# A change to a kernel

A Trainium2 kernel in raw Bass for eight cores. Each change is traced through the code before it is run; then its result is given, and at the end why.

## The inputs

From the reference program:

~~~python
kernel_name = 'mk_cond_seq_d2_seqx_r4_c5be8f'
~~~

The reference program's inputs, by name, type and shape, before any split over the cores:

~~~text
x: float32 [64, 64, 256]
cond_256: float32 [64, 64]
L0_cond_norm_w: float32 [256, 64]
L0_cond_up_w: float32 [2048, 256]
L0_cond_down_w: float32 [256, 1024]
L1_cond_Wd: float32 [128, 256]
L1_cond_bd: float32 [128]
L1_cond_Wu: float32 [256, 128]
L1_cond_bu: float32 [256]
L1_cond_Wdd: float32 [32768, 64]
L1_cond_bdd: float32 [32768]
L1_cond_Wdu: float32 [32768, 64]
L1_cond_bdu: float32 [32768]
~~~

## The kernel

This version passes the check below.

~~~python
from contextlib import ExitStack
import concourse.bass as bass
from concourse import mybir
from concourse.alu_op_type import AluOpType as ALU
ACT = mybir.ActivationFunctionType
AX = mybir.AxisListType
F32 = mybir.dt.float32
F32R = mybir.dt.float32r
BF16 = mybir.dt.bfloat16
CORES = 8
P = 128
BATCH, SEQ, D, C = 64, 64, 256, 64
FF, BN = 1024, 128
LOCAL = BATCH // CORES
TOKENS = LOCAL * SEQ
TILES = TOKENS // P
K = D // P
PER = P // SEQ
FC = FF // P
HALF = FF // 2
PIECES = 4
STEPS = 16
CHUNKS = 2 * BN // STEPS
DOWN_CHUNKS = CHUNKS // 2
SLOTS = 7
COLS = K * LOCAL
TILE = 32
BESIDE = P // TILE
COPIES = 3
GROUPS = ((0, 64), (64, 112), (112, P))
LOW_ON_GPSIMD = ((0, 1),)
LOW_ON_VECTOR = ((0, 0), (1, 0), (1, 1), (2, 0), (2, 1), (3, 0), (3, 1))
ROUND = 12582912.0
QMAX = 127.0
DELTA = 0.1
EPS = 1e-6
TINY = 1e-5
WARM = (4, 6, 2)
KEEP_WARM = (8, 2)
LAST_PIECES = ((0, 8), (8, 4), (12, 4))
PORTIONS = [(c, 0, STEPS) for c in range(CHUNKS - 1)] + [(CHUNKS - 1, first, steps) for first, steps in LAST_PIECES]
assert C * K == P and P * K == D and COLS <= TILE and STEPS * TILE <= HALF
def portions_until(matrix, end):
    return sum(matrix * BN <= c * STEPS + first < matrix * BN + end for c, first, _ in PORTIONS)
def build(nc, x_rows, cond_norm, up_w, down_w, gen_w, shared_rows, up_bias, out):
    with ExitStack() as ctx:
        def sb(name, shape, dt=F32):
            return ctx.enter_context(nc.sbuf_tensor(name, shape, dt))
        def sem(name):
            return ctx.enter_context(nc.semaphore(name))
        x_in = sb("x_in", [P, TILES, D])
        cond_norm_sb = sb("cond_norm_sb", [P, LOCAL + D])
        cond, norm = cond_norm_sb[:, 0:LOCAL], cond_norm_sb[0:C, LOCAL:LOCAL + D]
        cond_blocks = sb("cond_blocks", [P, TILE])
        scale_t = sb("scale_t", [P, K, LOCAL])
        up_hi = sb("up_hi", [P, PIECES, K, HALF], F32R)
        up_lo = sb("up_lo", [P, PIECES, K, HALF], F32R)
        down_q = sb("down_q", [P, FC, D], BF16)
        h_all = sb("h_all", [P, TILES, K, P])
        h_hi = sb("h_hi", [P, TILES, K, P], F32R)
        h_lo = sb("h_lo", [P, TILES, K, P], F32R)
        gelu = sb("gelu", [P, 2, HALF])
        hid = sb("hid", [P, 2, FF])
        quant = sb("quant", [P, 2, FF], BF16)
        quant_t = sb("quant_t", [P, 2, FC, P], BF16)
        meansq = sb("meansq", [P, TILES])
        rms = sb("rms", [P, 5, TILES])
        peak = sb("peak", [P, TILES, 4])
        factor = sb("factor", [P, TILES])
        numbers = sb("numbers", [P, 4])
        weight_sum = sb("weight_sum", [P, 3])
        ident = sb("ident", [P, P])
        ident_b = sb("ident_b", [P, P], BF16)
        ones = sb("ones", [P, P])
        x1 = sb("x1", [P, TILES, D])
        x1_t = sb("x1_t", [P, TILES, K, P])
        columns = sb("columns", [P, COPIES, HALF])
        chunk = sb("chunk", [P, SLOTS, STEPS, P])
        base = sb("base", [P, 2, K, P])
        shared_sb = sb("shared_sb", [P, 4 * D + 1])
        down_bias = shared_sb[:, 4 * D:4 * D + 1]
        up_bias_row = sb("up_bias_row", [1, D])
        up_bias_sb = sb("up_bias_sb", [P, D])
        with ExitStack() as start:
            up_raw = start.enter_context(nc.sbuf_tensor("up_raw", [P, PIECES, K, HALF], F32))
            down_raw = start.enter_context(nc.sbuf_tensor("down_raw", [P, FC, D], F32))
            down_size = start.enter_context(nc.sbuf_tensor("down_size", [P, FC, D], BF16))
            square = start.enter_context(nc.sbuf_tensor("square", [P, D], F32))
        w1 = sb("w1", [P, 2, LOCAL, K, P])
        x1_biased = sb("x1_biased", [P, TILES, D])
        out_sb = sb("out_sb", [P, TILES * D])
        down_relu = sb("down_relu", [P, TOKENS])
        banks = [ctx.enter_context(nc.psum_tensor(f"bank{i}", [P, HALF], F32)) for i in range(4)]
        bank_t = ctx.enter_context(nc.psum_tensor("bank_t", [P, FC, P], BF16))
        bank_y = ctx.enter_context(nc.psum_tensor("bank_y", [P, HALF], F32))
        bank_g = [ctx.enter_context(nc.psum_tensor(f"bank_g{i}", [P, HALF], F32)) for i in range(2)]
        gate_ps, val_ps = [banks[0], banks[2]], [banks[1], banks[3]]
        y_ps, x1_t_ps = [bank[:, 0:D] for bank in (bank_y, *banks[1:4])], bank_y[:, D:2 * D]
        x_t_ps = [bank[:, 0:D] for bank in (*bank_g, *banks[2:4])]
        up_bias_ps = banks[0][:, 0:D]
        down_ps, up_ps = banks[0], banks[1:4]
        cond_norm_in, x_here, down_in, shared_in, up_bias_in = (
            sem(n) for n in ("cond_norm_in", "x_here", "down_in", "shared_in", "up_bias_in"))
        up_in = [sem(f"up_in{n}") for n in range(PIECES)]
        chunk_here = [sem(f"chunk_here{s}") for s in range(SLOTS)]
        last_here = [sem(f"last_here{n}") for n in range(len(LAST_PIECES))]
        cleared, cond_cleared, identf_made, identity_made, ones_made, numbers_made, table_loaded = (
            sem(n) for n in ("cleared", "cond_cleared", "identf_made", "identity_made", "ones_made",
                             "numbers_made", "table_loaded"))
        cond_placed, scale_ready, scale_made = sem("cond_placed"), sem("scale_ready"), sem("scale_made")
        up_hi_made, up_lo_gpsimd, up_lo_vector = sem("up_hi_made"), sem("up_lo_gpsimd"), sem("up_lo_vector")
        weights_summed, weights_total, weight_steps, down_q_made = (
            sem(n) for n in ("weights_summed", "weights_total", "weight_steps", "down_q_made"))
        base_made, up_bias_spread, up_bias_made = (sem(n) for n in ("base_made", "up_bias_spread", "up_bias_made"))
        x_turned, h_scaled, h_hi_made, h_split = (sem(n) for n in ("x_turned", "h_scaled", "h_hi_made", "h_split"))
        squared, rms_steps = sem("squared"), sem("rms_steps")
        gate_ready, val_ready, gelu_done, hid_made = (
            sem(n) for n in ("gate_ready", "val_ready", "gelu_done", "hid_made"))
        peak_steps, hid_rounded, quant_made, quant_turned, quant_copied = (
            sem(n) for n in ("peak_steps", "hid_rounded", "quant_made", "quant_turned", "quant_copied"))
        factor_made, y_ready, x1_made, x1_turned, x1_copied, x1_biased_made = (
            sem(n) for n in ("factor_made", "y_ready", "x1_made", "x1_turned", "x1_copied", "x1_biased_made"))
        portion_made, portion_turned = sem("portion_made"), sem("portion_turned")
        w1_made = [sem(f"w1_{name}_made") for name in ("down", "up")]
        down_ready, relu_done, up_ready, out_made = (
            sem(n) for n in ("down_ready", "relu_done", "up_ready", "out_made"))
        out_stored = [sem(f"out_stored{g}") for g in range(len(GROUPS))]
        RMS_STEPS, PEAK_STEPS = 7, 4
        block = ctx.enter_context(nc.Block())
        def out_cols(g):
            a, b = GROUPS[g]
            return slice(TILES * K * a, TILES * K * b)
        def low_up_block(engine, n, k, made):
            engine.wait_ge(up_hi_made, n * K + k + 1)
            engine.tensor_tensor(up_lo[:, n, k, :], up_raw[:, n, k, :], up_hi[:, n, k, :].bitcast(F32),
                                 ALU.subtract).then_inc(made, 1)
        def place_portion(engine, q):
            c, step, steps = PORTIONS[q]
            matrix, first = c // DOWN_CHUNKS, c % DOWN_CHUNKS * STEPS + step
            cols = slice(first, first + steps)
            made = columns[:, q % COPIES, 0:steps * TILE].rearrange("p (n m) -> p n m", m=TILE)[:, :, 0:COLS]
            shared = base[:, matrix, :, cols].unsqueeze(1).to_broadcast([P, LOCAL, K, steps])
            engine.wait_ge(base_made, 1)
            engine.wait_ge(portion_turned, q + 1)
            engine.tensor_tensor(w1[:, matrix, :, :, cols], made.rearrange("p n (k b) -> p b k n", k=K), shared, ALU.add
                                 ).then_inc(w1_made[matrix], 1)
        @block.sync
        def _(sp):
            def load_up(n):
                sp.dma_start(up_raw[:, n], up_w[n]).then_inc(up_in[n], 16)
            def load_chunk(c):
                slot = c % SLOTS
                if c >= SLOTS:
                    sp.wait_ge(portion_made, c - SLOTS + 1)
                if c < CHUNKS - 1:
                    sp.dma_start(chunk[:, slot], gen_w[c]).then_inc(chunk_here[slot], 16)
                    return
                for (first, steps), here in zip(LAST_PIECES, last_here):
                    piece = slice(first, first + steps)
                    sp.dma_start(chunk[:, slot, piece, :], gen_w[c][:, piece, :]).then_inc(here, 16)
            sp.dma_start(cond_norm_sb[:], cond_norm).then_inc(cond_norm_in, 16)
            load_up(0)
            sp.dma_start(x_in[:], x_rows).then_inc(x_here, 16)
            for n in range(1, PIECES):
                load_up(n)
            load_chunk(0)
            load_chunk(1)
            sp.dma_start(shared_sb[:], shared_rows).then_inc(shared_in, 16)
            sp.dma_start(up_bias_row[:], up_bias).then_inc(up_bias_in, 16)
            sp.dma_start(down_raw[:], down_w).then_inc(down_in, 16)
            for c in range(2, CHUNKS):
                load_chunk(c)
            for g in range(len(GROUPS)):
                sp.wait_ge(out_made, g + 1)
                sp.dma_start(out[:, out_cols(g)], out_sb[:, out_cols(g)]).then_inc(out_stored[g], 16)
            for stored in out_stored:
                sp.wait_ge(stored, 16)
        @block.gpsimd
        def _(pool):
            pool.memset(ones[:], 1.0).then_inc(ones_made, 1)
            minus_half, eps, one_half, magic = (numbers[:, n:n + 1] for n in range(4))
            for place, value in ((minus_half, -0.5), (eps, EPS), (one_half, 1.5), (magic, ROUND)):
                pool.memset(place, value).then_inc(numbers_made, 1)
            pool.memset(ident[:], 0.0).then_inc(cleared, 1)
            pool.wait_ge(cleared, 1)
            pool.affine_select(out=ident[:], in_=ident[:], compare_op=ALU.not_equal, fill=1.0, base=0,
                               pattern=[[-1, P]], channel_multiplier=1).then_inc(identf_made, 1)
            pool.wait_ge(identf_made, 1)
            pool.tensor_copy(ident_b[:], ident[:]).then_inc(identity_made, 1)
            for n, k in LOW_ON_GPSIMD:
                low_up_block(pool, n, k, up_lo_gpsimd)
            v, guess, sq, fix, r = (rms[:, n, :] for n in range(5))
            of_tiles = lambda number: number.to_broadcast([P, TILES])
            pool.wait_ge(numbers_made, 3)
            pool.wait_ge(squared, TILES)
            for n, (result, one, other, op) in enumerate((
                    (v, meansq[:], of_tiles(eps), ALU.add), (guess, v, of_tiles(minus_half), ALU.pow),
                    (sq, guess, guess, ALU.mult), (sq, sq, v, ALU.mult), (fix, sq, of_tiles(minus_half), ALU.mult),
                    (fix, fix, of_tiles(one_half), ALU.add), (r, guess, fix, ALU.mult))):
                if n:
                    pool.wait_ge(rms_steps, n)
                pool.tensor_tensor(result, one, other, op).then_inc(rms_steps, 1)
            for q in range(DOWN_CHUNKS):
                place_portion(pool, q)
            pool.wait_ge(up_bias_made, 1)
            for t in range(TILES):
                pool.wait_ge(x1_made, t + 1)
                pool.tensor_tensor(x1_biased[:, t, :], x1[:, t, :], up_bias_sb[:], ALU.add).then_inc(x1_biased_made, 1)
        @block.scalar
        def _(act):
            def high_up(n):
                act.wait_ge(up_in[n], 16)
                for k in range(K):
                    act.copy(up_hi[:, n, k, :], up_raw[:, n, k, :]).then_inc(up_hi_made, 1)
            def mean_squares(t):
                act.wait_ge(x_here, 16)
                if t:
                    act.wait_ge(squared, t)
                act.activation(square[:], x_in[:, t, :], ACT.Square, scale=D ** -0.5,
                               accum_out=meansq[:, t:t + 1]).then_inc(squared, 1)
            def gelu_half(t, half):
                act.wait_ge(gate_ready, t * 2 + half + 1)
                act.wait_ge(rms_steps, RMS_STEPS)
                if t:
                    act.wait_ge(hid_made, t * 2 + half - 1)
                act.activation(gelu[:, half, :], gate_ps[half][:], ACT.Gelu, scale=rms[:, 4, t:t + 1]
                               ).then_inc(gelu_done, 1)
            def copy_quant(t):
                act.wait_ge(quant_turned, t + 1)
                if t >= 2:
                    act.wait_ge(y_ready, t - 1)
                for n in range(2):
                    blocks = slice(n * FC // 2, (n + 1) * FC // 2)
                    act.copy(quant_t[:, t % 2, blocks, :], bank_t[:, blocks, :]).then_inc(quant_copied, 1)
            def copy_x1(t):
                act.wait_ge(x1_turned, t + 1)
                act.copy(x1_t[:, t].rearrange("p k c -> p (k c)"), x1_t_ps).then_inc(x1_copied, 1)
            def high_h(t):
                act.wait_ge(h_scaled, t + 1)
                act.copy(h_hi[:, t], h_all[:, t]).then_inc(h_hi_made, 1)
            def round_hid(t):
                values = hid[:, t % 2]
                act.wait_ge(peak_steps, (t + 1) * PEAK_STEPS)
                act.activation(values, values, ACT.Identity, scale=peak[:, t, 3:4], bias=magic
                               ).then_inc(hid_rounded, 1)
            magic = numbers[:, 3:4]
            w = down_raw[:].rearrange("p c d -> p (c d)")
            act.wait_ge(numbers_made, 4)
            act.activation(weight_sum[:, 1:2], numbers[:, 0:1], ACT.Gelu).then_inc(table_loaded, 1)
            high_up(0)
            mean_squares(0)
            mean_squares(1)
            high_h(0)
            high_h(1)
            high_up(1)
            mean_squares(2)
            mean_squares(3)
            high_up(2)
            high_up(3)
            gelu_half(0, 0)
            high_h(2)
            gelu_half(0, 1)
            high_h(3)
            gelu_half(1, 0)
            round_hid(0)
            gelu_half(1, 1)
            copy_quant(0)
            gelu_half(2, 0)
            act.wait_ge(down_in, 16)
            act.activation(down_size[:], down_raw[:], ACT.Abs, accum_out=weight_sum[:, 0:1]).then_inc(weights_summed, 1)
            round_hid(1)
            gelu_half(2, 1)
            act.wait_ge(weight_steps, 2)
            act.activation(w, w, ACT.Identity, scale=weight_sum[:, 2:3], bias=magic).then_inc(weight_steps, 1)
            copy_quant(1)
            gelu_half(3, 0)
            round_hid(2)
            gelu_half(3, 1)
            copy_quant(2)
            round_hid(3)
            copy_x1(0)
            copy_x1(1)
            copy_quant(3)
            copy_x1(2)
            copy_x1(3)
            act.wait_ge(up_bias_spread, 1)
            act.copy(up_bias_sb[:], up_bias_ps).then_inc(up_bias_made, 1)
            act.wait_ge(shared_in, 16)
            act.wait_ge(down_ready, 1)
            act.activation(down_relu[:], down_ps[:], ACT.Relu, bias=down_bias).then_inc(relu_done, 1)
        @block.vector
        def _(dve):
            def place_cond():
                dve.memset(cond_blocks[:], 0.0).then_inc(cond_cleared, 1)
                dve.wait_ge(cond_norm_in, 16)
                dve.wait_ge(cond_cleared, 1)
                for k in range(K):
                    rows = slice(k * C, (k + 1) * C)
                    dve.tensor_scalar(cond_blocks[rows, k * LOCAL:(k + 1) * LOCAL], cond[rows, :], DELTA, None,
                                      ALU.mult).then_inc(cond_placed, 1)
            def make_base():
                dve.wait_ge(shared_in, 16)
                dve.scalar_tensor_tensor(out=base[:].rearrange("p m k c -> p (m k c)"), in0=shared_sb[:, 2 * D:4 * D],
                                         scalar=DELTA, in1=shared_sb[:, 0:2 * D], op0=ALU.mult, op1=ALU.add
                                         ).then_inc(base_made, 1)
            def make_scale():
                dve.wait_ge(scale_ready, 1)
                dve.tensor_scalar(scale_t[:].rearrange("p k b -> p (k b)"), bank_y[:, 0:K * LOCAL], 1.0, None,
                                  ALU.add).then_inc(scale_made, 1)
                dve.wait_ge(scale_made, 1)
            def scale_x(t):
                dve.wait_ge(x_turned, t + 1)
                dve.tensor_tensor(h_all[:, t].rearrange("p k (b l) -> p k b l", b=PER),
                                  x_t_ps[t].rearrange("p (k b l) -> p k b l", k=K, b=PER),
                                  scale_t[:, :, t * PER:(t + 1) * PER].unsqueeze(3).to_broadcast([P, K, PER, SEQ]),
                                  ALU.mult).then_inc(h_scaled, 1)
            def low_h(t):
                dve.wait_ge(h_hi_made, t + 1)
                dve.tensor_tensor(h_lo[:, t], h_all[:, t], h_hi[:, t].bitcast(F32), ALU.subtract).then_inc(h_split, 1)
            def gate(t, half):
                dve.wait_ge(gelu_done, t * 2 + half + 1)
                dve.wait_ge(val_ready, t * 2 + half + 1)
                if t >= 2:
                    dve.wait_ge(quant_made, t - 1)
                dve.tensor_tensor(hid[:, t % 2, half * HALF:(half + 1) * HALF], gelu[:, half, :], val_ps[half][:],
                                  ALU.mult).then_inc(hid_made, 1)
            def quantise(t):
                top, clipped, inverse, scale = (peak[:, t, n:n + 1] for n in range(4))
                values, r, done = hid[:, t % 2], rms[:, 4, t:t + 1], t * PEAK_STEPS
                dve.wait_ge(hid_made, t * 2 + 2)
                dve.tensor_reduce(top, values, AX.X, ALU.max, apply_absolute_value=True).then_inc(peak_steps, 1)
                dve.wait_ge(rms_steps, RMS_STEPS)
                dve.wait_ge(peak_steps, done + 1)
                dve.tensor_scalar(clipped, top, r, TINY, ALU.mult, ALU.max).then_inc(peak_steps, 1)
                dve.wait_ge(peak_steps, done + 2)
                dve.reciprocal(inverse, clipped).then_inc(peak_steps, 1)
                dve.wait_ge(peak_steps, done + 3)
                dve.tensor_scalar(scale, inverse, r, QMAX, ALU.mult, ALU.mult).then_inc(peak_steps, 1)
            def clip(t):
                values = hid[:, t % 2]
                dve.wait_ge(hid_rounded, t + 1)
                if t >= 2:
                    dve.wait_ge(quant_turned, t - 1)
                dve.tensor_scalar(quant[:, t % 2], values, ROUND, QMAX, ALU.subtract, ALU.min).then_inc(quant_made, 1)
            def weight_scale():
                mean, inverse = (weight_sum[:, n:n + 1] for n in (1, 2))
                dve.wait_ge(table_loaded, 1)
                dve.wait_ge(weights_total, 1)
                dve.tensor_scalar(mean, bank_y[:, 0:1], 1.0 / (D * FF), TINY, ALU.mult, ALU.max
                                  ).then_inc(weight_steps, 1)
                dve.wait_ge(weight_steps, 1)
                dve.reciprocal(inverse, mean).then_inc(weight_steps, 1)
            def clip_weights():
                w, w_q = (tensor[:].rearrange("p c d -> p (c d)") for tensor in (down_raw, down_q))
                dve.wait_ge(weight_steps, 3)
                dve.tensor_scalar(w_q, w, ROUND, 1.0, ALU.subtract, ALU.min).then_inc(weight_steps, 1)
                dve.wait_ge(weight_steps, 4)
                dve.tensor_scalar(w_q, w_q, -1.0, None, ALU.max).then_inc(down_q_made, 1)
            def residual(t):
                dve.wait_ge(peak_steps, t * PEAK_STEPS + 2)
                dve.tensor_scalar(factor[:, t:t + 1], peak[:, t, 1:2], weight_sum[:, 1:2], 1.0 / QMAX,
                                  ALU.mult, ALU.mult).then_inc(factor_made, 1)
                dve.wait_ge(factor_made, t + 1)
                dve.wait_ge(x_here, 16)
                dve.wait_ge(y_ready, t + 1)
                dve.scalar_tensor_tensor(out=x1[:, t, :], in0=y_ps[t], scalar=factor[:, t:t + 1], in1=x_in[:, t, :],
                                         op0=ALU.mult, op1=ALU.add).then_inc(x1_made, 1)
            def turn_portion(q):
                cols = slice(0, PORTIONS[q][2] * TILE)
                dve.wait_ge(portion_made, q + 1)
                if q >= COPIES:
                    matrix, n = divmod(q - COPIES, DOWN_CHUNKS)
                    dve.wait_ge(w1_made[matrix], n + 1)
                dve.transpose(columns[:, q % COPIES, cols], bank_g[q % 2][:, cols]).then_inc(portion_turned, 1)
            def finish(g):
                a, b = GROUPS[g]
                dve.wait_ge(x1_biased_made, TILES)
                dve.wait_ge(up_ready, g + 1)
                dve.tensor_tensor(out_sb[:, out_cols(g)].rearrange("p (t k c) -> p t k c", t=TILES, k=K),
                                  up_ps[g][:, 0:TILES * K * (b - a)].rearrange("p (t k c) -> p t k c", t=TILES, k=K),
                                  x1_biased[:].rearrange("p t (k c) -> p t k c", k=K)[:, :, :, a:b],
                                  ALU.add).then_inc(out_made, 1)
            place_cond()
            make_scale()
            low_up_block(dve, *LOW_ON_VECTOR[0], up_lo_vector)
            scale_x(0)
            scale_x(1)
            low_h(0)
            scale_x(2)
            low_h(1)
            scale_x(3)
            for n, k in LOW_ON_VECTOR[1:]:
                low_up_block(dve, n, k, up_lo_vector)
            gate(0, 0)
            low_h(2)
            low_h(3)
            gate(0, 1)
            quantise(0)
            turn_portion(0)
            gate(1, 0)
            make_base()
            clip(0)
            gate(1, 1)
            quantise(1)
            turn_portion(1)
            gate(2, 0)
            weight_scale()
            clip(1)
            turn_portion(2)
            gate(2, 1)
            quantise(2)
            turn_portion(3)
            clip_weights()
            gate(3, 0)
            clip(2)
            turn_portion(4)
            gate(3, 1)
            quantise(3)
            residual(0)
            residual(1)
            turn_portion(5)
            clip(3)
            turn_portion(6)
            residual(2)
            turn_portion(7)
            residual(3)
            for q in range(DOWN_CHUNKS, 13):
                turn_portion(q)
                place_portion(dve, q)
            finish(0)
            turn_portion(13)
            place_portion(dve, 13)
            turn_portion(14)
            turn_portion(15)
            place_portion(dve, 14)
            turn_portion(16)
            place_portion(dve, 15)
            turn_portion(17)
            place_portion(dve, 16)
            place_portion(dve, 17)
            finish(1)
            finish(2)
        @block.tensor
        def _(pe):
            def up_product(t, half):
                for n, (bank, ready, used) in enumerate(((gate_ps[half], gate_ready, gelu_done),
                                                         (val_ps[half], val_ready, hid_made))):
                    piece = 2 * half + n
                    pe.wait_ge(h_split, t + 1)
                    if t:
                        pe.wait_ge(used, t * 2 + half - 1)
                    for k in range(K):
                        if t == 0 and (piece, k) in LOW_ON_GPSIMD:
                            pe.wait_ge(up_lo_gpsimd, LOW_ON_GPSIMD.index((piece, k)) + 1)
                        elif t == 0:
                            pe.wait_ge(up_lo_vector, LOW_ON_VECTOR.index((piece, k)) + 1)
                        hi, lo = h_hi[:, t, k, :], h_lo[:, t, k, :]
                        pe.matmul(bank[:], lo, up_hi[:, piece, k, :], start=(k == 0), stop=False)
                        pe.matmul(bank[:], hi, up_lo[:, piece, k, :], start=False, stop=False)
                        last = pe.matmul(bank[:], hi, up_hi[:, piece, k, :], start=False, stop=(k == K - 1))
                    last.then_inc(ready, 1)
            def turn_x(t):
                for k in range(K):
                    cols = slice(k * P, (k + 1) * P)
                    last = pe.transpose(x_t_ps[t][:, cols], x_in[:, t, cols], ident[:])
                last.then_inc(x_turned, 1)
            def turn_quant(t):
                pe.wait_ge(quant_made, t + 1)
                if t:
                    pe.wait_ge(quant_copied, t * 2)
                for c in range(FC):
                    last = pe.transpose(bank_t[:, c, :], quant[:, t % 2, c * P:(c + 1) * P], ident_b[:])
                last.then_inc(quant_turned, 1)
            def down_project(t):
                if t:
                    pe.wait_ge(gelu_done, 2 * TILES)
                    pe.wait_ge(hid_made, 2 * TILES)
                for c in range(FC):
                    if c % (FC // 2) == 0:
                        pe.wait_ge(quant_copied, t * 2 + 1 + c // (FC // 2))
                    last = pe.matmul(y_ps[t], quant_t[:, t % 2, c, :], down_q[:, c, :], start=(c == 0), stop=(c == FC - 1))
                last.then_inc(y_ready, 1)
            def turn_x1(t):
                pe.wait_ge(x1_made, t + 1)
                if t:
                    pe.wait_ge(x1_copied, t)
                for k in range(K):
                    last = pe.transpose(x1_t_ps[:, k * P:(k + 1) * P], x1[:, t, k * P:(k + 1) * P], ident[:])
                last.then_inc(x1_turned, 1)
            def make_portion(q):
                c, first, steps = PORTIONS[q]
                slot = c % SLOTS
                if c < CHUNKS - 1:
                    pe.wait_ge(chunk_here[slot], 16 * (c // SLOTS + 1))
                else:
                    pe.wait_ge(last_here[LAST_PIECES.index((first, steps))], 16)
                if q >= 2:
                    pe.wait_ge(portion_turned, q - 1)
                for n in range(BESIDE):
                    own = slice(n * TILE, (n + 1) * TILE)
                    last = pe.matmul(bank_g[q % 2][own, 0:steps * TILE], cond_blocks[:],
                                     chunk[:, slot, first:first + steps, own], start=True, stop=True,
                                     tile_position=(0, n * TILE))
                last.then_inc(portion_made, 1)
            def adapter_down():
                pe.wait_ge(w1_made[0], portions_until(0, BN))
                pe.wait_ge(x1_copied, TILES)
                pe.wait_ge(up_bias_made, 1)
                for b in range(LOCAL):
                    t, tokens = b // PER, slice(b % PER * SEQ, (b % PER + 1) * SEQ)
                    for k in range(K):
                        last = pe.matmul(down_ps[:, b * SEQ:(b + 1) * SEQ], w1[:, 0, b, k, :], x1_t[:, t, k, tokens],
                                         start=(k == 0), stop=(k == K - 1))
                last.then_inc(down_ready, 1)
            def adapter_up(g):
                first, end = GROUPS[g]
                cols = K * (end - first)
                pe.wait_ge(relu_done, 1)
                pe.wait_ge(x1_made, TILES)
                pe.wait_ge(w1_made[1], portions_until(1, end))
                for b in range(LOCAL):
                    t, rows = b // PER, slice(b % PER * SEQ, (b % PER + 1) * SEQ)
                    last = pe.matmul(up_ps[g][rows, t * cols:(t + 1) * cols], down_relu[:, b * SEQ:(b + 1) * SEQ],
                                     w1[:, 1, b, :, first:end], start=True, stop=True)
                last.then_inc(up_ready, 1)
            def warm(products):
                for _ in range(products):
                    pe.matmul(banks[0][:, 0:P], ones[:], ones[:], start=True, stop=True)
            pe.wait_ge(ones_made, 1)
            warm(WARM[0])
            pe.wait_ge(cond_norm_in, 16)
            for k in range(K):
                last = pe.matmul(bank_y[:, k * LOCAL:(k + 1) * LOCAL], norm[:, k * P:(k + 1) * P], cond[0:C, :],
                                 start=True, stop=True)
            last.then_inc(scale_ready, 1)
            warm(WARM[1])
            pe.wait_ge(identf_made, 1)
            pe.wait_ge(x_here, 16)
            for t in range(TILES):
                turn_x(t)
            warm(WARM[2])
            up_product(0, 0)
            pe.wait_ge(h_scaled, TILES)
            up_product(0, 1)
            pe.wait_ge(cond_placed, K)
            make_portion(0)
            up_product(1, 0)
            pe.wait_ge(identity_made, 1)
            up_product(1, 1)
            make_portion(1)
            turn_quant(0)
            up_product(2, 0)
            make_portion(2)
            pe.wait_ge(weights_summed, 1)
            pe.wait_ge(scale_made, 1)
            pe.matmul(bank_y[:, 0:1], ones[:], weight_sum[:, 0:1], start=True, stop=True).then_inc(weights_total, 1)
            up_product(2, 1)
            make_portion(3)
            turn_quant(1)
            up_product(3, 0)
            make_portion(4)
            up_product(3, 1)
            make_portion(5)
            turn_quant(2)
            pe.wait_ge(gelu_done, 2 * TILES)
            pe.wait_ge(up_bias_in, 16)
            pe.matmul(up_bias_ps, ones[0:1, :], up_bias_row[:], start=True, stop=True).then_inc(up_bias_spread, 1)
            pe.wait_ge(down_q_made, 1)
            down_project(0)
            down_project(1)
            make_portion(6)
            turn_x1(0)
            turn_x1(1)
            down_project(2)
            turn_quant(3)
            make_portion(7)
            turn_x1(2)
            down_project(3)
            make_portion(8)
            turn_x1(3)
            make_portion(9)
            adapter_down()
            make_portion(10)
            make_portion(11)
            make_portion(12)
            adapter_up(0)
            make_portion(13)
            warm(KEEP_WARM[0])
            make_portion(14)
            warm(KEEP_WARM[1])
            for q in range(15, len(PORTIONS)):
                make_portion(q)
            adapter_up(1)
            adapter_up(2)
def shared_layouts(np, up_w, down_w, wd, bd, wu, bu, wdd, bdd, wdu, bdu):
    chunks = lambda a: a.reshape(P, DOWN_CHUNKS, STEPS, P).transpose(1, 0, 2, 3)
    down_gen = chunks(wdd.reshape(BN, K, P, C).transpose(1, 3, 0, 2))
    up_gen = chunks(wdu.reshape(K, P, BN, C).transpose(0, 3, 1, 2))
    down_rows = lambda a: a.reshape(BN, K, P).transpose(2, 1, 0)
    up_rows = lambda a: a.reshape(K, P, BN).transpose(2, 0, 1)
    both = lambda a, b: np.stack([down_rows(a), up_rows(b)], axis=1)
    halves = up_w.reshape(2, 2, HALF, K, P)[::-1].transpose(1, 0, 4, 3, 2)
    return {
        "up_w": halves.reshape(PIECES, P, K, HALF),
        "down_w": down_w.reshape(D, FC, P).transpose(2, 1, 0),
        "gen_w": np.concatenate([down_gen, up_gen]),
        "shared_rows": np.concatenate([both(wd, wu).reshape(P, 2 * D), both(bdd, bdu).reshape(P, 2 * D), bd.reshape(BN, 1)],
                                      axis=1),
        "up_bias": bu.reshape(1, D),
    }
def core_layouts(np, x, cond, norm_w):
    return {
        "x_rows": x.reshape(TILES, P, D).transpose(1, 0, 2),
        "cond_norm": np.tile(np.concatenate([cond.T, norm_w.T], axis=1), (K, 1)),
    }
def kernel(x, cond_256, L0_cond_norm_w, L0_cond_up_w, L0_cond_down_w, L1_cond_Wd, L1_cond_bd, L1_cond_Wu,
           L1_cond_bu, L1_cond_Wdd, L1_cond_bdd, L1_cond_Wdu, L1_cond_bdu):
    import numpy as np
    import concourse.bacc as bacc
    from concourse.bass_utils import run_bass_kernel_spmd
    x, cond = np.asarray(x), np.asarray(cond_256)
    norm_w = np.asarray(L0_cond_norm_w)
    weights = [np.asarray(a) for a in (L0_cond_up_w, L0_cond_down_w, L1_cond_Wd, L1_cond_bd,
                                       L1_cond_Wu, L1_cond_bu, L1_cond_Wdd, L1_cond_bdd, L1_cond_Wdu, L1_cond_bdu)]
    shared = {name: np.ascontiguousarray(a) for name, a in shared_layouts(np, *weights).items()}
    cores = []
    for core in range(CORES):
        own = slice(core * LOCAL, (core + 1) * LOCAL)
        arrays = {name: np.ascontiguousarray(a) for name, a in core_layouts(np, x[own], cond[own], norm_w).items()}
        cores.append({**arrays, **shared})
    nc = bacc.Bacc("TRN2", target_bir_lowering=False, num_devices=1)
    args = {name: nc.dram_tensor(f"in_{name}", a.shape, mybir.dt.from_np(a.dtype), kind="ExternalInput").ap()
            for name, a in cores[0].items()}
    out = nc.dram_tensor("out", [P, TILES * D], F32, kind="ExternalOutput").ap()
    build(nc, **args, out=out)
    r = run_bass_kernel_spmd(nc, [{f"in_{name}": a for name, a in arrays.items()} for arrays in cores],
                             core_ids=list(range(CORES)))
    def joined(made):
        parts = [made[:, TILES * K * a:TILES * K * b].reshape(P, TILES, K, b - a) for a, b in GROUPS]
        return np.concatenate(parts, axis=3).transpose(1, 0, 2, 3).reshape(LOCAL, SEQ, D)
    return np.concatenate([joined(r.results[core]["out"]) for core in range(CORES)])
~~~

## The check

Each version is built for the chip and then run in the instruction-level simulator with its race detector on. The run must end, and the outputs must be finite and agree with the reference within bounds. A version can fail by a data race, a semaphore race, a deadlock, NaN or inf, wrong values, a read of memory that it has not written, or a refusal by the build. The simulator fills memory that was never written with NaN and refuses most reads of bytes that still belong to an earlier tile. The race detector takes semaphore waits and drains, with what follows from them, as order. Queue order serves between TensorE's matmuls and transposes, except in the row-tile case below; on another engine it does not order a compute instruction's write after an earlier compute instruction's read, whatever the distance. It also counts as data races, when nothing orders them, two engines on one PSUM bank and 32-partition quadrant, reads included; two matmuls from different row tiles of one tiling mode into one bank and quadrant; and two Pool instructions in which different Q7 cores both read or both write the same 16 partitions, the cores being counted from each operand's start partition. A wait on an engine's compute instruction covers its earlier compute instructions. Most reads of SBUF or PSUM bytes last written under another tensor's name are refused, padding included.

## Change 1, to the kernel above

~~~diff
--- before.py
+++ after.py
@@ -27,17 +27,19 @@
 TILE = 32
 BESIDE = P // TILE
 COPIES = 3
-GROUPS = ((0, 64), (64, 112), (112, P))
-LOW_ON_GPSIMD = ((0, 1),)
-LOW_ON_VECTOR = ((0, 0), (1, 0), (1, 1), (2, 0), (2, 1), (3, 0), (3, 1))
+GROUPS = ((0, 64), (64, 96), (96, P))
+LOW_ON_GPSIMD = ((3, 1),)
+LOW_ON_VECTOR = ((0, 0), (0, 1), (1, 0), (1, 1), (2, 0), (2, 1), (3, 0))
 ROUND = 12582912.0
 QMAX = 127.0
 DELTA = 0.1
 EPS = 1e-6
 TINY = 1e-5
-WARM = (4, 6, 2)
-KEEP_WARM = (8, 2)
-LAST_PIECES = ((0, 8), (8, 4), (12, 4))
+WARM = (5, 4, 6)
+KEEP_WARM = 5
+PAIRS = 2
+LAST_PIECES = ((0, 8), (8, 4), (12, 2), (14, 2))
+ON_GPSIMD = CHUNKS - 1
 PORTIONS = [(c, 0, STEPS) for c in range(CHUNKS - 1)] + [(CHUNKS - 1, first, steps) for first, steps in LAST_PIECES]
 assert C * K == P and P * K == D and COLS <= TILE and STEPS * TILE <= HALF
 def portions_until(matrix, end):
@@ -72,6 +74,7 @@
         ident = sb("ident", [P, P])
         ident_b = sb("ident_b", [P, P], BF16)
         ones = sb("ones", [P, P])
+        dense = sb("dense", [P, HALF], BF16)
         x1 = sb("x1", [P, TILES, D])
         x1_t = sb("x1_t", [P, TILES, K, P])
         columns = sb("columns", [P, COPIES, HALF])
@@ -104,6 +107,7 @@
         up_in = [sem(f"up_in{n}") for n in range(PIECES)]
         chunk_here = [sem(f"chunk_here{s}") for s in range(SLOTS)]
         last_here = [sem(f"last_here{n}") for n in range(len(LAST_PIECES))]
+        dense_made = sem("dense_made")
         cleared, cond_cleared, identf_made, identity_made, ones_made, numbers_made, table_loaded = (
             sem(n) for n in ("cleared", "cond_cleared", "identf_made", "identity_made", "ones_made",
                              "numbers_made", "table_loaded"))
@@ -159,16 +163,14 @@
                     piece = slice(first, first + steps)
                     sp.dma_start(chunk[:, slot, piece, :], gen_w[c][:, piece, :]).then_inc(here, 16)
             sp.dma_start(cond_norm_sb[:], cond_norm).then_inc(cond_norm_in, 16)
-            load_up(0)
             sp.dma_start(x_in[:], x_rows).then_inc(x_here, 16)
-            for n in range(1, PIECES):
+            for n in range(PIECES):
                 load_up(n)
+            sp.dma_start(down_raw[:], down_w).then_inc(down_in, 16)
             load_chunk(0)
-            load_chunk(1)
             sp.dma_start(shared_sb[:], shared_rows).then_inc(shared_in, 16)
             sp.dma_start(up_bias_row[:], up_bias).then_inc(up_bias_in, 16)
-            sp.dma_start(down_raw[:], down_w).then_inc(down_in, 16)
-            for c in range(2, CHUNKS):
+            for c in range(1, CHUNKS):
                 load_chunk(c)
             for g in range(len(GROUPS)):
                 sp.wait_ge(out_made, g + 1)
@@ -187,25 +189,31 @@
                                pattern=[[-1, P]], channel_multiplier=1).then_inc(identf_made, 1)
             pool.wait_ge(identf_made, 1)
             pool.tensor_copy(ident_b[:], ident[:]).then_inc(identity_made, 1)
+            def inverse_rms(pair):
+                tiles = slice(pair * PAIRS, (pair + 1) * PAIRS)
+                v, guess, sq, fix, r = (rms[:, n, tiles] for n in range(5))
+                of_tiles = lambda number: number.to_broadcast([P, PAIRS])
+                pool.wait_ge(squared, (pair + 1) * PAIRS)
+                for n, (result, one, other, op) in enumerate((
+                        (v, meansq[:, tiles], of_tiles(eps), ALU.add), (guess, v, of_tiles(minus_half), ALU.pow),
+                        (sq, guess, guess, ALU.mult), (sq, sq, v, ALU.mult), (fix, sq, of_tiles(minus_half), ALU.mult),
+                        (fix, fix, of_tiles(one_half), ALU.add), (r, guess, fix, ALU.mult))):
+                    if n:
+                        pool.wait_ge(rms_steps, pair * RMS_STEPS + n)
+                    pool.tensor_tensor(result, one, other, op).then_inc(rms_steps, 1)
+            pool.wait_ge(numbers_made, 3)
+            inverse_rms(0)
             for n, k in LOW_ON_GPSIMD:
                 low_up_block(pool, n, k, up_lo_gpsimd)
-            v, guess, sq, fix, r = (rms[:, n, :] for n in range(5))
-            of_tiles = lambda number: number.to_broadcast([P, TILES])
-            pool.wait_ge(numbers_made, 3)
-            pool.wait_ge(squared, TILES)
-            for n, (result, one, other, op) in enumerate((
-                    (v, meansq[:], of_tiles(eps), ALU.add), (guess, v, of_tiles(minus_half), ALU.pow),
-                    (sq, guess, guess, ALU.mult), (sq, sq, v, ALU.mult), (fix, sq, of_tiles(minus_half), ALU.mult),
-                    (fix, fix, of_tiles(one_half), ALU.add), (r, guess, fix, ALU.mult))):
-                if n:
-                    pool.wait_ge(rms_steps, n)
-                pool.tensor_tensor(result, one, other, op).then_inc(rms_steps, 1)
+            inverse_rms(1)
             for q in range(DOWN_CHUNKS):
                 place_portion(pool, q)
             pool.wait_ge(up_bias_made, 1)
             for t in range(TILES):
                 pool.wait_ge(x1_made, t + 1)
                 pool.tensor_tensor(x1_biased[:, t, :], x1[:, t, :], up_bias_sb[:], ALU.add).then_inc(x1_biased_made, 1)
+            for q in range(DOWN_CHUNKS, ON_GPSIMD):
+                place_portion(pool, q)
         @block.scalar
         def _(act):
             def high_up(n):
@@ -220,7 +228,7 @@
                                accum_out=meansq[:, t:t + 1]).then_inc(squared, 1)
             def gelu_half(t, half):
                 act.wait_ge(gate_ready, t * 2 + half + 1)
-                act.wait_ge(rms_steps, RMS_STEPS)
+                act.wait_ge(rms_steps, RMS_STEPS * (t // PAIRS + 1))
                 if t:
                     act.wait_ge(hid_made, t * 2 + half - 1)
                 act.activation(gelu[:, half, :], gate_ps[half][:], ACT.Gelu, scale=rms[:, 4, t:t + 1]
@@ -247,31 +255,31 @@
             w = down_raw[:].rearrange("p c d -> p (c d)")
             act.wait_ge(numbers_made, 4)
             act.activation(weight_sum[:, 1:2], numbers[:, 0:1], ACT.Gelu).then_inc(table_loaded, 1)
-            high_up(0)
             mean_squares(0)
             mean_squares(1)
             high_h(0)
+            high_up(0)
             high_h(1)
             high_up(1)
             mean_squares(2)
+            high_up(2)
             mean_squares(3)
-            high_up(2)
             high_up(3)
             gelu_half(0, 0)
             high_h(2)
+            high_h(3)
             gelu_half(0, 1)
-            high_h(3)
             gelu_half(1, 0)
             round_hid(0)
+            act.wait_ge(down_in, 16)
+            act.activation(down_size[:], down_raw[:], ACT.Abs, accum_out=weight_sum[:, 0:1]).then_inc(weights_summed, 1)
             gelu_half(1, 1)
             copy_quant(0)
             gelu_half(2, 0)
-            act.wait_ge(down_in, 16)
-            act.activation(down_size[:], down_raw[:], ACT.Abs, accum_out=weight_sum[:, 0:1]).then_inc(weights_summed, 1)
             round_hid(1)
-            gelu_half(2, 1)
             act.wait_ge(weight_steps, 2)
             act.activation(w, w, ACT.Identity, scale=weight_sum[:, 2:3], bias=magic).then_inc(weight_steps, 1)
+            gelu_half(2, 1)
             copy_quant(1)
             gelu_half(3, 0)
             round_hid(2)
@@ -329,7 +337,7 @@
                 values, r, done = hid[:, t % 2], rms[:, 4, t:t + 1], t * PEAK_STEPS
                 dve.wait_ge(hid_made, t * 2 + 2)
                 dve.tensor_reduce(top, values, AX.X, ALU.max, apply_absolute_value=True).then_inc(peak_steps, 1)
-                dve.wait_ge(rms_steps, RMS_STEPS)
+                dve.wait_ge(rms_steps, RMS_STEPS * (t // PAIRS + 1))
                 dve.wait_ge(peak_steps, done + 1)
                 dve.tensor_scalar(clipped, top, r, TINY, ALU.mult, ALU.max).then_inc(peak_steps, 1)
                 dve.wait_ge(peak_steps, done + 2)
@@ -380,65 +388,62 @@
                                   up_ps[g][:, 0:TILES * K * (b - a)].rearrange("p (t k c) -> p t k c", t=TILES, k=K),
                                   x1_biased[:].rearrange("p t (k c) -> p t k c", k=K)[:, :, :, a:b],
                                   ALU.add).then_inc(out_made, 1)
+            dve.memset(dense[:], 1.0).then_inc(dense_made, 1)
             place_cond()
             make_scale()
-            low_up_block(dve, *LOW_ON_VECTOR[0], up_lo_vector)
             scale_x(0)
             scale_x(1)
             low_h(0)
+            low_up_block(dve, *LOW_ON_VECTOR[0], up_lo_vector)
+            low_up_block(dve, *LOW_ON_VECTOR[1], up_lo_vector)
             scale_x(2)
+            scale_x(3)
             low_h(1)
-            scale_x(3)
-            for n, k in LOW_ON_VECTOR[1:]:
+            for n, k in LOW_ON_VECTOR[2:]:
                 low_up_block(dve, n, k, up_lo_vector)
             gate(0, 0)
             low_h(2)
             low_h(3)
             gate(0, 1)
             quantise(0)
+            gate(1, 0)
+            clip(0)
             turn_portion(0)
-            gate(1, 0)
-            make_base()
-            clip(0)
             gate(1, 1)
             quantise(1)
+            weight_scale()
+            make_base()
+            gate(2, 0)
+            clip(1)
             turn_portion(1)
-            gate(2, 0)
-            weight_scale()
-            clip(1)
-            turn_portion(2)
             gate(2, 1)
             quantise(2)
-            turn_portion(3)
             clip_weights()
             gate(3, 0)
             clip(2)
-            turn_portion(4)
+            turn_portion(2)
             gate(3, 1)
             quantise(3)
+            turn_portion(3)
             residual(0)
             residual(1)
+            clip(3)
+            turn_portion(4)
+            residual(2)
             turn_portion(5)
-            clip(3)
-            turn_portion(6)
-            residual(2)
-            turn_portion(7)
             residual(3)
-            for q in range(DOWN_CHUNKS, 13):
+            for q in range(6, 12):
+                turn_portion(q)
+            turn_portion(12)
+            finish(0)
+            turn_portion(13)
+            turn_portion(14)
+            turn_portion(15)
+            finish(1)
+            place_portion(dve, 15)
+            for q in range(16, len(PORTIONS)):
                 turn_portion(q)
                 place_portion(dve, q)
-            finish(0)
-            turn_portion(13)
-            place_portion(dve, 13)
-            turn_portion(14)
-            turn_portion(15)
-            place_portion(dve, 14)
-            turn_portion(16)
-            place_portion(dve, 15)
-            turn_portion(17)
-            place_portion(dve, 16)
-            place_portion(dve, 17)
-            finish(1)
             finish(2)
         @block.tensor
         def _(pe):
@@ -525,9 +530,10 @@
                 last.then_inc(up_ready, 1)
             def warm(products):
                 for _ in range(products):
-                    pe.matmul(banks[0][:, 0:P], ones[:], ones[:], start=True, stop=True)
+                    pe.matmul(banks[0][:], dense[:, 0:P], dense[:], start=True, stop=True)
+            pe.wait_ge(dense_made, 1)
+            warm(WARM[0])
             pe.wait_ge(ones_made, 1)
-            warm(WARM[0])
             pe.wait_ge(cond_norm_in, 16)
             for k in range(K):
                 last = pe.matmul(bank_y[:, k * LOCAL:(k + 1) * LOCAL], norm[:, k * P:(k + 1) * P], cond[0:C, :],
@@ -542,25 +548,23 @@
             up_product(0, 0)
             pe.wait_ge(h_scaled, TILES)
             up_product(0, 1)
+            up_product(1, 0)
+            up_product(1, 1)
             pe.wait_ge(cond_placed, K)
             make_portion(0)
-            up_product(1, 0)
             pe.wait_ge(identity_made, 1)
-            up_product(1, 1)
-            make_portion(1)
             turn_quant(0)
-            up_product(2, 0)
-            make_portion(2)
             pe.wait_ge(weights_summed, 1)
             pe.wait_ge(scale_made, 1)
             pe.matmul(bank_y[:, 0:1], ones[:], weight_sum[:, 0:1], start=True, stop=True).then_inc(weights_total, 1)
+            up_product(2, 0)
             up_product(2, 1)
-            make_portion(3)
+            make_portion(1)
             turn_quant(1)
             up_product(3, 0)
-            make_portion(4)
+            make_portion(2)
             up_product(3, 1)
-            make_portion(5)
+            make_portion(3)
             turn_quant(2)
             pe.wait_ge(gelu_done, 2 * TILES)
             pe.wait_ge(up_bias_in, 16)
@@ -568,29 +572,34 @@
             pe.wait_ge(down_q_made, 1)
             down_project(0)
             down_project(1)
-            make_portion(6)
+            make_portion(4)
             turn_x1(0)
             turn_x1(1)
             down_project(2)
             turn_quant(3)
-            make_portion(7)
+            make_portion(5)
             turn_x1(2)
             down_project(3)
+            make_portion(6)
+            turn_x1(3)
+            make_portion(7)
+            adapter_down()
             make_portion(8)
-            turn_x1(3)
             make_portion(9)
-            adapter_down()
+            pe.wait_ge(relu_done, 1)
             make_portion(10)
+            warm(KEEP_WARM)
             make_portion(11)
             make_portion(12)
             adapter_up(0)
+            warm(KEEP_WARM)
             make_portion(13)
-            warm(KEEP_WARM[0])
+            warm(KEEP_WARM)
             make_portion(14)
-            warm(KEEP_WARM[1])
-            for q in range(15, len(PORTIONS)):
+            make_portion(15)
+            adapter_up(1)
+            for q in range(16, len(PORTIONS)):
                 make_portion(q)
-            adapter_up(1)
             adapter_up(2)
 def shared_layouts(np, up_w, down_w, wd, bd, wu, bu, wdd, bdd, wdu, bdu):
     chunks = lambda a: a.reshape(P, DOWN_CHUNKS, STEPS, P).transpose(1, 0, 2, 3)
~~~

### Trace

1. Hunks in order.
- Constants: GROUPS (0,64),(64,96),(96,128). The low blocks move, so (3,1) is on Pool and (0,1) on DVE. LAST_PIECES has four pieces, so PORTIONS has 15+4=19 entries, q 0..18. ON_GPSIMD=15.
- New bf16 `dense` tensor and `dense_made`.
- SP load order: x before the up pieces, `down_w` before the chunks.
- Pool: rms in two pairs (`rms_steps` 7, then 14). Pool also places q 8..14 after `x1_biased`.
- ACT: reordered; `gelu_half` waits 7 or 14.
- DVE: `quantise` waits 7 or 14; dense memset; new order of turns. DVE places only q 15..18, and `finish(1)` comes before `place_portion(dve, 15)`.
- PE: warm uses all of banks[0] and `dense`; new order of portions; a wait on `relu_done` before portion 10; `adapter_up(1)` after portion 15.

2. Space. `dense` adds 1024 B. Per partition the persistent tensors come to about 157 KB and the start/overlay region is 29,696 B, about 187,000 B in all against about 212,992 B. This closes.

3. Is `dense` legal and written first? `dve.memset(dense[:], 1.0).then_inc(dense_made, 1)` precedes everything on DVE, and PE waits `dense_made` first. The matmul has stationary [128,128] bf16, moving [128,512] bf16 and an fp32 output of 512 columns, one bank. It closes.

4. Does the wider warm disturb bank 0? WARM[0..2] run before `up_product(0, 0)`, whose first matmul has start set. The KEEP_WARM calls follow `pe.wait_ge(relu_done, 1)`, so the ACT reads of `down_ps` are over, and `up_bias_ps` was copied before `adapter_down`. It closes.

5. rms pairs. Pair 0 waits `squared` 2 and its steps wait 1..6. Pair 1 waits `squared` 4 and 7+n. Its first step has no step wait, but it touches columns 2:4 only. ACT and DVE wait 7 for t=0,1 and 14 for t=2,3. Pool alone increments `rms_steps`. It closes.

6. Low block (3,1) on Pool waits `up_hi_made` 8. ACT reaches `high_up(3)` without any rms wait, so there is no cycle. PE waits `up_lo_gpsimd` 1 in `up_product(0, 1)`, piece 3, k=1. `LOW_ON_VECTOR` order equals the DVE call order: (0,0),(0,1),(1,0),(1,1),(2,0),(2,1),(3,0).

7. Overlay. w1 (16,384 B) lies over `up_raw`. Could Pool's write at q=0 pass its own read of (3,1)? `make_portion(0)` follows `up_product(0, 1)`, which waited `up_lo_gpsimd`. DVE turns portion 0 after it and Pool waits `portion_turned` 1, so the read is ordered. `x1_biased` lies over half of `down_raw`; `x1_made` follows `down_q_made` through PE. `out_sb` takes the other half, ordered by `up_ready`. `down_relu` lies over `down_size`, ordered from `weights_summed` through `down_ready`. These close.

8. Deadlock in the middle. PE runs up(1,1), portion 0, `turn_quant(0)` (quant_made 1). DVE `clip(0)` comes after gate(1,0), whose `val_ready` 3 is already issued. `weights_summed` needs `round_hid(0)`, which needs only `quantise(0)`. up(2,0) needs gelu_done 3 and hid_made 3; up(2,1) needs 4 and 4. DVE `weight_scale` waits the matmul that precedes up(2,0). ACT `copy_quant(1)` needs `clip(1)`, which comes before gate(2,1). up(3,0) needs 5, up(3,1) needs 6. All are reachable.

9. Deadlock later. `make_portion(4)` needs turned 3; `residual(0)` and `residual(1)` need y_ready 1, 2; portion 5 needs turned 4; `residual(3)` needs `down_project(3)`, which needs `copy_quant(3)`. `adapter_down` needs w1_made[0] 8 from Pool, fed by turns 6 and 7. Turn 11 needs w1_made[1] 1, placed by Pool after `x1_biased`, which needs only x1 and `up_bias_made`. `adapter_up(0)` waits `portions_until(1, 64)` = 4, and DVE turn 12 precedes `finish(0)`. There is no cycle.

10. Chunks. Chunk 7 reuses slot 0 after portion_made 1; chunk 15 uses slot 1 after portion_made 9. The four last pieces each have a semaphore. It closes.

11. Who increments w1_made[1]? Pool does for q=8..14 (7 increments) and DVE for q=15..18 (4), total 11. `adapter_up(2)` waits `portions_until(1, 128)` = 7+4 = 11, so it needs all of them. Can the smaller waits be met by a mixture?
 - `adapter_up(1)`: `portions_until(1, 96)` counts starts 128..223, c=8..13, so 6. DVE's place 15 comes after `finish(1)`, which waits `up_ready` 2, so these six are Pool's q 8..13.
 - Turn 16: divmod(13,8)=(1,5), wait 6; already known through `finish(1)`.
 - Turn 17: divmod(14,8)=(1,6), wait 7, meant to say that Pool has placed q=14.

12. Is Pool's place 14 ordered before DVE's place 15? DVE runs turn 14, turn 15 (w1_made[1] ≥ 5), `finish(1)` (six placed), place 15 (`portion_turned` 16, its own), turn 16, place 16, turn 17. Place 14 needs turn 14, but nothing on DVE waits for place 14 itself. With Pool at 6, DVE's increments from 15 and 16 make 7 and 8. So `dve.wait_ge(w1_made[matrix], n + 1)` with value 7 can be met without Pool's seventh increment.

13. Consequence. Portion 14 sits in `columns[:, 2]` (14%3=2) and turn 17 writes `columns[:, 2, 0:64]` (17%3=2). Pool's read in place 14 is then not ordered before this write. Besides its piece of the chunk, PE's `make_portion(17)` waits only `portion_turned` 16, so it gives no edge from Pool's place 14. Turn 18 waits 8, with portion 15 in slot 0 placed by DVE; that count is mixed too. The fault is in the count: increments from two engines on one semaphore, unordered with each other, and a wait that either can meet.

14. Other new accesses: `up_ps[1]` is 4·2·32=256 columns and group 2 the same; `out_cols` partition 1024 columns. Transposes of 64 columns are two 32 blocks. These close.

15. Weighing. Everything else closes. The surviving fault is the w1_made[1] wait of 7, ambiguous between Pool's q=14 and DVE's q=15/16. The ambiguous wait is met before the columns overwrite it fails to guard, so a semaphore race is expected first, with the data race on `columns` as its companion.

Verdict before the run: it fails with a semaphore race (chance of passing: 6 in 100).

### Result

The version failed with a data race.

~~~text
RaceCondition: Single-core race (core 0)
WRITE(columns) without proper synchronization with prior op READ(columns) which is Pool instruction #47, but this WRITE is only synchronized with Pool instructions through #46.
Prior Instruction I-196 :  PL TensorTensor wait:S[portion_turned]>=15 out=[dt.float32@w1_set+2144:[[4096, 128], [128, 16], [1, 16]]] in=[dt.float32@columns_set+1024:[[1536, 128], [1, 8], [8, 2], [32, 16]], dt.float32@base_set+352:[[512, 128], [0, 8], [128, 2], [1, 16]]] op=AluOpType.add  update:S[w1_up_made]++1
Current Instruction I-513 : DVE StreamTranspose wait:S[w1_up_made]>=7 out=[dt.float32@columns_set+1024:[[1536, 128], [1, 64]]] in=[dt.float32@bank_g1_set:[[512, 128], [1, 64]]]  update:S[portion_turned]++1
~~~

## Trying a fix

Steps 12 and 13: instruction #47 is Pool's placement of portion 14, reading `columns` at offset 1024. The `StreamTranspose` is turn 17, whose `w1_up_made` wait for 7 DVE's own increments can fill. DVE must wait for Pool's seventh before its first.

~~~diff
--- before.py
+++ after.py
@@ -441,4 +441,5 @@
             turn_portion(15)
             finish(1)
+            dve.wait_ge(w1_made[1], ON_GPSIMD - DOWN_CHUNKS)
             place_portion(dve, 15)
             for q in range(16, len(PORTIONS)):
~~~

The added wait is for 15 - 8 = 7, and no DVE increment precedes it, so it counts Pool's seven. Turn 17 then follows the read of portion 14, and turn 18's count of 8 means portion 15. Totals stay 11. Pool needs only turn 14 for its last placement, already issued, so no cycle appears. The remaining risk is a fault elsewhere that the first race hid. Chance of passing: 90 in 100.

The patched version passed the check.

The pass confirms the order: `w1_made[1]` reaches 7 through Pool alone before DVE first raises it, so the patch cures the fault; on a chip the patched version was not run. That DVE must wait "before its first" is too strong: with a separate semaphore for DVE's placements, turn 17 alone would have to wait for Pool's seventh. Given up is the overlap of DVE's placements 15 and 16 with Pool's placement 14. No other place needs mending.

## Why change 1 failed

A wait for a count proves one particular read only if the count cannot be reached without it. An increment that a wait did not count is safe when it is ordered after the wait or after the counted increments; in the patched version DVE's increments follow Pool's seven. In the kernel before the change DVE alone placed q 8 to 17, so each count named one engine's work. The Trainium skill's overview page adds that engines run in parallel and that unsynchronised access to the same memory is a real hazard: a late Pool read on a chip could take turned portion 17 as portion 14 (not run).

The trace in hindsight. Step 15 went wrong. Steps 12 and 13 had the exact pair, but step 15 called the `columns` race a "companion" and forecast a semaphore race because the wait is "met before" the overwrite. It assumed that the detector reports this mixed count itself, although the six proven Pool increments and DVE's own place 15 already make 7. The check text says that the detector takes semaphore waits and drains, with what follows from them, as order. Step 13 had already shown that no such order runs from Pool's read to the write, which by itself makes a data race. Step 12's "can be met" does not depend on timing: six Pool increments are proven and two DVE placements precede, so 7 never needs Pool's seventh.

Turn 18's count is mixed, as step 13 says, but it guards its slot: its wait of 8 cannot be met without the DVE's increment for q=15, because Pool gives at most 7, so that slot's reader is covered.

To carry over. When a change splits the increments of one counting semaphore between two engines, list for each wait which increments can have come by then and which of them are already proven to the waiting engine; if those already proven reach the count without the one that the wait should prove, look for the buffer reuse that the wait should guard, and forecast a data race where nothing else orders it.
